# A change to a kernel

A Trainium2 kernel in raw Bass. Each change is traced through the code before it is run; then its result is given, and at the end why.

## The inputs

The reference program's inputs, by name, type and shape:

~~~text
x: float32 [16, 128, 512]
ctx_2048: float32 [16, 128, 512]
L0_xattn_w: float32 [512]
L0_xattn_u: float32 [512]
L0_ffn_gate_w: float32 [8, 512]
L0_ffn_expert_gate_w: float32 [8, 256, 512]
L0_ffn_expert_up_w: float32 [8, 256, 512]
L0_ffn_expert_down_w: float32 [8, 512, 256]
L0_ffn_shared_gate_w: float32 [1024, 512]
L0_ffn_shared_up_w: float32 [1024, 512]
L0_ffn_shared_down_w: float32 [512, 1024]
L0_ffn_shared_expert_gate_w: float32 [1, 512]
~~~

## The kernel

This version passes the check below. Parts that the changes do not touch are left out, as marked.

~~~python
from contextlib import ExitStack
import concourse.bass as bass
from concourse import mybir
F32, F16, I32, U32 = mybir.dt.float32, mybir.dt.float16, mybir.dt.int32, mybir.dt.uint32
ALU, ACT, AX = mybir.AluOpType, mybir.ActivationFunctionType, mybir.AxisListType
ds = bass.ds
P = 128
B, T, H = 16, 128, 512
E, IE, IS, TOPK = 8, 256, 1024, 2
HC = H // P
IC = IE // P
SU = IS // IE
NSLOT = (TOPK * B * T + E * (P - 1)) // P
GUW, DW = HC * 2 * IE, IC * H
UW = GUW + DW
LAG = 2
NX = LAG + 1
NB = 6
SPLIT0 = 1
XS = 1024.0
EPS = 1e-5
RN = E + 1
SHARED, ROUTER = E, E + 1
S_GU, S_D, TANH, KAPPA, YINV = range(5)
HI_LO = [(0, 0), (0, 1), (1, 0)]
WKV0 = E * UW
SH0 = WKV0 + 4 * 2 * H
N_EXP = SU * B
GATHERS = 4
PADS = B * T
LISTS = E * B
XW = H + E
TOP_STEPS, GATE_STEPS, NORM_STEPS, SCALE_STEPS = 5, 1, 4, 10
CONSTS, WKVC = 17, 6
LIST_STEPS, ZEROS, PROBS = 5, 5, 4
def wait_from(eng, sem, value):
    if not (isinstance(value, int) and value <= 0):
        eng.wait_ge(sem, value)
def span(ap, start, n):
    return ap[:, start:start + n] if isinstance(start, int) else ap[:, ds(start, n)]
def rows(dram, t):
    return dram[t * P:(t + 1) * P, :] if isinstance(t, int) else dram[ds(t * P, P), :]
def turns(eng, turn):
    for i in range(SPLIT0):
        turn(i)
    turn(SPLIT0, shared_split=True)
    turn(LAG, j=0, se=0)
    turn(LAG + 1, j=1, se=1, he=0)
    turn(LAG + 2, j=2, se=2, he=1, le=0)
    with eng.Fori(LAG + 3, LAG + E - 1) as i:
        turn(i, j=i - LAG, se=i - LAG, he=i - (LAG + 1), le=i - (LAG + 2))
    turn(LAG + E - 1, j=E - 1, he=E - 2, le=E - 3)
    turn(LAG + E, j=E, le=E - 2)
    with eng.Fori(LAG + E + 1, B - 2) as i:
        turn(i, j=i - LAG)
    turn(B - 2, j=B - 2 - LAG)
    turn(B - 1, j=B - 1 - LAG)
class Link:
    def __init__(self, eng, sem):
        self.eng, self.sem, self.n = eng, sem, 0
    def __call__(self, ins):
        self.n += 1
        ins.then_inc(self.sem, 1)
        self.eng.wait_ge(self.sem, self.n)
def build(nc, x, ctx_t, wu, wr, wgu, wd, out):
    ctx = ExitStack()
    with ctx:
        def sb(name, shape, dt=F32):
            return ctx.enter_context(nc.sbuf_tensor(name, shape, dt))
        def bank(name):
            return ctx.enter_context(nc.psum_tensor(name, [P, 512], F32))
        def sems(names):
            return [ctx.enter_context(nc.semaphore(n)) for n in names.split()]
        xn_dram = nc.dram_tensor("xn_rows", (B * T + P, XW), F32).ap()
        ids_dram = nc.dram_tensor("lists", ((LISTS + 1) * P, 1), I32).ap()
        ids_tiles = ids_dram.rearrange("(r p) a -> r (p a)", p=P)
        wall = sb("wall", [P, SH0 + SU * UW])
        wall16 = wall[:, :].bitcast(F16)
        xt = sb("xt", [P, NX * 2 * H], F16)
        xb, cb = sb("xb", [P, NB * XW]), sb("cb", [P, 2 * H])
        kb, yb, xnb = sb("kb", [P, H]), sb("yb", [P, H]), sb("xnb", [P, H])
        growth, decay = sb("growth", [P, HC * T]), sb("decay", [P, HC * T])
        th = [sb(f"th{i}", [P, IE]) for i in range(2)]
        hb = [sb(f"hb{i}", [P, IE]) for i in range(2)]
        hx = [sb(f"hx{i}", [P, 2 * IE], F16) for i in range(2)]
        junk = sb("junk", [P, GUW // 2], mybir.dt.bfloat16)
        ident, ones, tri = sb("ident", [P, P]), sb("ones", [P, P]), sb("tri", [P, P])
        wkvc, wu_sb = sb("wkvc", [P, 8, HC]), sb("wu_sb", [P, 2 * HC])
        wr_raw, wr_hl = sb("wr_raw", [P, HC * RN]), sb("wr_hl", [P, 2, HC * RN], F16)
        st6, mv, nrm = sb("st6", [P, 2, 6]), sb("mv", [P, 2, 2]), sb("nrm", [P, 2, 4])
        mhalf, warm = sb("mhalf", [P, 1]), sb("warm", [P, 1])
        ssq, ssqe = sb("ssq", [P, 2 * SU]), sb("ssqe", [P, 4])
        scw, scf, sci = sb("scw", [P, 2]), sb("scf", [P, 10]), sb("sci", [P, 9], I32)
        scl = sb("scl", [P, (E + 2) * 5])
        lgt, mx8, ix8 = sb("lgt", [P, RN]), sb("mx8", [P, 8]), sb("ix8", [P, 8], U32)
        sg = sb("sg", [P, 1])
        lga, mxa, chosen = sb("lga", [P, B * E]), sb("mxa", [P, B]), sb("chosen", [P, TOPK])
        gate = sb("gate", [P, B])
        ones2, mask, pos2 = sb("ones2", [P, TOPK, E]), sb("mask", [P, E]), sb("pos2", [P, TOPK, E])
        starts, counts, pos = sb("starts", [P, E]), sb("counts", [P, E]), sb("pos", [P, E])
        posf = sb("posf", [P, TOPK])
        posi, toki, listi = sb("posi", [P, TOPK], I32), sb("toki", [P, 1], I32), sb("listi", [P, 1], I32)
        eidi, idsi, wsl = sb("eidi", [P, NSLOT], I32), sb("idsi", [P, NSLOT], I32), sb("wsl", [P, NSLOT])
        iota8, iotaj, iotap = sb("iota8", [P, E]), sb("iotaj", [P, NSLOT]), sb("iotap", [P, 1])
        half_y = sb("half_y", [P, 1])
        def taken(n, at=[0]):
            at[0] += n
            return cb[:, at[0] - n:at[0]]
        r_d, r_sum, r_inv = taken(B * E), taken(B), taken(B)
        r_cnt, r_tiles, r_end, r_off = taken(E).bitcast(I32), taken(E), taken(E), taken(E)
        r_cmp, r_eid, r_row, r_one, r_of = taken(NSLOT * E), taken(NSLOT), taken(E), taken(E), taken(2)
        ids_back, ids_float = yb[0:NSLOT, 0:P].bitcast(I32), yb[0:NSLOT, P:2 * P]
        late = [(B - NB + k) % NB for k in range(NB)]
        xg = [xb[:, k * XW:(k + 1) * XW] for k in late[0:GATHERS]]
        ye = [xb[:, k * XW:k * XW + H] for k in late[GATHERS:]]
        xe = [kb[:, :].bitcast(F16), xnb[:, :].bitcast(F16)]
        KT, YT, XT, LG = bank("KT"), bank("YT"), bank("XT"), bank("LG")
        GU = [bank("GU0"), bank("GU1")]
        HT, DN = bank("HT"), bank("DN")
        small_ld, x_ld, c_ld, e_ld = sems("small_ld x_ld c_ld e_ld")
        sh_ld, sh_lo = sems("sh_ld0 sh_ld1 sh_ld2 sh_ld3"), sems("sh_lo0 sh_lo1 sh_lo2 sh_lo3")
        xn_st, out_st, added = sems("xn_st out_st added")
        consts, tables, tables_act = sems("consts tables tables_act")
        stat1, agg1, norm1, k_rdy, k_t, kp1, exps, v1, v2 = sems(
            "stat1 agg1 norm1 k_rdy k_t kp1 exps v1 v2")
        scans, nd, rcp, ymul, y_rdy, y_t, x1_rdy, stat2, agg2, norm2 = sems(
            "scans nd rcp ymul y_rdy y_t x1_rdy stat2 agg2 norm2")
        xn_rdy, xn_t, x_hi, x_lo, logits, lg_rdy, gate_tanh, top, gated = sems(
            "xn_rdy xn_t x_hi x_lo logits lg_rdy gate_tanh top gated")
        gu, tanh, a1, h_rdy, h_t, h_hi, h_lo, dn, dn_free = sems("gu tanh a1 h_rdy h_t h_hi h_lo dn dn_free")
        sq, sq_sum, sq_red, exponents, scale_step, w_hi, w_ws, w_lo = sems(
            "sq sq_sum sq_red exponents scale_step w_hi w_ws w_lo")
        token, masked, ranked, listed, scattered, probs_st, weighed, rt, rt_exp, rt_pos = sems(
            "token masked ranked listed scattered probs_st weighed rt rt_exp rt_pos")
        ids_zero, ids_zst, ids_ld, ids_f, ids_t, ids_rdy = sems("ids_zero ids_zst ids_ld ids_f ids_t ids_rdy")
        gather = sems("gather0 gather1 gather2 gather3")
        g_t, g_hi, g_lo, wr_lo, half_rdy, waited = sems("g_t g_hi g_lo wr_lo half_rdy waited")
        def wkv(t, r, n=1):
            if isinstance(t, int):
                return wall[:, WKV0 + ((t % 2) * 4 + r) * H:WKV0 + ((t % 2) * 4 + r + n) * H]
            return wall[:, ds((t % 2) * (4 * H) + (WKV0 + r * H), n * H)]
        def wkv_chunk(t, r, c):
            off = WKV0 + r * H + c * T
            if isinstance(t, int):
                return wall[:, (t % 2) * 4 * H + off:(t % 2) * 4 * H + off + T]
            return wall[:, ds((t % 2) * (4 * H) + off, T)]
        def part(buf, t):
            return buf[:, (t % 2) * H:(t % 2 + 1) * H] if isinstance(t, int) else buf[:, ds((t % 2) * H, H)]
        def xrow(t):
            return span(xb, (t % NB) * XW, H)
        def xt_row(t, lo):
            return span(xt, (t % NX) * (2 * H) + lo * H, H)
        def split(base, off, n):
            return wall16[:, 2 * base + off:2 * base + off + n] if isinstance(base, int) \
                else wall16[:, ds(base * 2 + off, n)]
        def gate_up(base, lo, c, n=1):
            return split(base, lo * GUW + c * 2 * IE, n * 2 * IE)
        def down(base, lo, c, n=1):
            return split(base, 2 * GUW + lo * DW + c * H, n * H)
        def scale(row, k):
            return span(scl, row * 5 + k, 1)
        def sh_base(s):
            return SH0 + s * UW
        def plain(eng):
            eng.sem_inc(waited, 1)
        block = ctx.enter_context(nc.Block())
        @block.sync
        def _(sp):
            def load_x(t):
                wait_from(sp, out_st, (t - (NB - 1)) * 16)
                plain(sp)
                wait_from(sp, x_ld, t * 16)
                plain(sp)
                sp.dma_start(xrow(t), rows(x, t)).then_inc(x_ld, 16)
            def load_ctx(t):
                wait_from(sp, y_rdy, t - 1)
                plain(sp)
                wait_from(sp, c_ld, t * 16)
                plain(sp)
                sp.dma_start(part(cb, t), rows(ctx_t, t)).then_inc(c_ld, 16)
            def store_xn(t):
                sp.wait_ge(xn_rdy, t + 1)
                plain(sp)
                sp.dma_start(rows(xn_dram, t)[:, 0:H], xnb[:]).then_inc(xn_st, 16)
            def store_sum(j):
                sp.wait_ge(dn_free, j + 1)
                plain(sp)
                wait_from(sp, out_st, j * 16)
                plain(sp)
                sp.dma_start(rows(out, j), xrow(j)).then_inc(out_st, 16)
            def load_expert(e):
                base = (e + 1) * UW
# ... lines 193 to 199 left out
                sp.dma_start(span(wall, base, GUW), src[0]).then_inc(e_ld, 16)
                sp.dma_start(span(wall, base + GUW, DW), src[1]).then_inc(e_ld, 16)
            sp.dma_start(wu_sb[:], wu).then_inc(small_ld, 16)
            sp.dma_start(wr_raw[:], wr).then_inc(small_ld, 16)
            load_x(0)
            load_ctx(0)
            sp.wait_ge(ids_zero, 2)
            sp.dma_start(ids_tiles[0:LISTS, :], xnb[:, 0:P].bitcast(I32)).then_inc(ids_zst, 16)
            sp.dma_start(ids_tiles[LISTS:LISTS + 1, :], xnb[0:1, 0:P].bitcast(I32)).then_inc(ids_zst, 16)
            sp.dma_start(xn_dram[PADS:PADS + P, 0:H], yb[:]).then_inc(ids_zst, 16)
            sp.dma_start(xn_dram[PADS:PADS + P, H:XW], yb[:, 0:E]).then_inc(ids_zst, 16)
            sp.dma_start(out[PADS:PADS + P, :], yb[:]).then_inc(ids_zst, 16)
            for s in range(SU):
                sp.dma_start(span(wall, (4 + s) * UW, GUW), wgu[E + s]).then_inc(sh_ld[s], 16)
                sp.dma_start(span(wall, (4 + s) * UW + GUW, DW), wd[E + s]).then_inc(sh_ld[s], 16)
                if s == 0:
                    load_x(1)
                    load_ctx(1)
                    load_x(2)
            load_expert(0)
            load_expert(1)
            def turn(i, j=None, se=None, he=None, le=None, shared_split=False):
                is_first, is_last = isinstance(i, int) and i == 0, isinstance(i, int) and i == B - 1
                if not is_first and not is_last:
                    load_ctx(i + 1)
                if se is not None and not (isinstance(se, int) and se < 2):
                    load_expert(se)
                if not is_first:
                    store_xn(i - 1)
                if j is not None and not (isinstance(j, int) and j == 0):
                    store_sum(j - 1)
                if not (isinstance(i, int) and (i == 0 or i >= B - 2)):
                    load_x(i + 2)
            turns(sp, turn)
            store_xn(B - 1)
            sp.wait_ge(y_rdy, B)
            load_expert(E - 1)
            store_sum(B - LAG - 1)
            sp.wait_ge(rt, PROBS)
            sp.dma_start(xn_dram[0:PADS, H:XW].rearrange("(t p) e -> p t e", p=P),
                         r_d.rearrange("p (t e) -> p t e", e=E)).then_inc(probs_st, 16)
            for j in range(B - LAG, B - 1):
                store_sum(j)
            store_sum(B - 1)
            sp.wait_ge(out_st, 16 * B)
            sp.wait_ge(added, 16 * NSLOT)
        @block.gpsimd
        def _(pool):
            link = Link(pool, consts)
            pool.memset(yb[:], 0.0).then_inc(ids_zero, 1)
            pool.iota(xnb[:, 0:P].bitcast(I32), [[1, P]], base=PADS, channel_multiplier=0).then_inc(ids_zero, 1)
            for buf in (ssq, ssqe, scf, sci):
                link(pool.memset(buf[:], 0))
            link(pool.memset(mhalf[:], -0.5))
            link(pool.memset(ones[:], 1.0))
            link(pool.memset(ident[:], 0.0))
            link(pool.affine_select(out=ident[:], in_=ident[:], compare_op=ALU.not_equal, fill=1.0,
                                    base=0, pattern=[[-1, P]], channel_multiplier=1))
            link(pool.affine_select(out=tri[:], in_=ones[:], compare_op=ALU.is_gt, fill=0.0,
                                    base=0, pattern=[[1, P]], channel_multiplier=-1))
            link(pool.iota(decay[:], [[0, HC], [1, T]], base=0, channel_multiplier=0,
                           allow_small_or_imprecise_dtypes=True))
            link(pool.iota(toki[:], [[0, 1]], base=0, channel_multiplier=1))
            for buf, pattern, channel in ((iota8, [[1, E]], 0), (iotaj, [[1, NSLOT]], 0), (iotap, [[0, 1]], 1),
                                          (starts, [[B * T, E]], 0), (counts, [[B * T, E]], 0)):
                link(pool.iota(buf[:], pattern, base=0, channel_multiplier=channel,
                               allow_small_or_imprecise_dtypes=True))
            link(pool.memset(warm[:], 0.0))
            assert link.n == CONSTS
            def norm(t, k, stats_rdy, steps, used):
                pool.wait_ge(stats_rdy, t + 1)
                wait_from(pool, used, t)
                plain(pool)
                nc.gpsimd.tensor_scalar(nrm[:, k, 0:1], mv[:, k, 1:2], EPS, None, ALU.add).then_inc(steps, 1)
                nc.gpsimd.tensor_scalar(nrm[:, k, 1:2], mv[:, k, 0:1], -1.0, None, ALU.mult).then_inc(steps, 1)
                pool.wait_ge(steps, t * NORM_STEPS + 2)
                nc.gpsimd.tensor_tensor(nrm[:, k, 2:3], nrm[:, k, 0:1], mhalf[:], ALU.pow).then_inc(steps, 1)
                pool.wait_ge(steps, t * NORM_STEPS + 3)
                nc.gpsimd.tensor_tensor(nrm[:, k, 3:4], nrm[:, k, 1:2], nrm[:, k, 2:3], ALU.mult).then_inc(steps, 1)
            def first_product(t):
                pool.wait_ge(c_ld, t * 16 + 16)
                pool.wait_ge(exps, t + 1)
                nc.gpsimd.tensor_tensor(wkv(t, 1), wkv(t, 0), part(cb, t), ALU.mult).then_inc(v1, 1)
            def second_product(t):
                nc.gpsimd.tensor_tensor(wkv(t, 3), wkv(t, 2), part(cb, t), ALU.mult).then_inc(v2, 1)
            def expert_lo(e, k):
                raw = (e + 1) * UW + k * (GUW // 2)
                hi, lo = (gate_up(e * UW, q, 0, HC) if k < 2 else down(e * UW, q, 0, IC) for q in range(2))
                if k == 0:
                    pool.wait_ge(w_ws, e * 3 + 3)
                if k < 2:
# ... lines 291 to 295 left out
            def scales(k, row):
                base = 0 if isinstance(k, int) and k == 0 else k * SCALE_STEPS + 1
                TS, n = nc.gpsimd.tensor_scalar, 0
                def step(ins, wait=True):
                    nonlocal n
                    n += 1
                    ins.then_inc(scale_step, 1)
                    if wait:
                        pool.wait_ge(scale_step, base + n)
                        plain(pool)
# ... lines 306 to 308 left out
                e_gu, e_d, h_gu, h_d, tmp = (scf[:, c:c + 1] for c in (0, 1, 2, 3, 9))
                step(TS(scf[:, 0:4], sci[:, 0:4], 1.0, None, ALU.mult))
                step(TS(scf[:, 4:6], scf[:, 2:4], -1.0, 205.0, ALU.mult, ALU.add), False)
                step(TS(field[TANH], h_gu, 38.0, None, ALU.add), False)
                step(TS(tmp, h_gu, 2.0, 83.0, ALU.mult, ALU.add), False)
                step(TS(field[YINV], e_gu, -84.0, None, ALU.add))
                step(nc.gpsimd.tensor_tensor(field[KAPPA], tmp, e_gu, ALU.subtract), False)
                step(nc.gpsimd.tensor_tensor(field[YINV], field[YINV], h_d, ALU.add))
                step(TS(field[YINV], field[YINV], 0.0, 254.0, ALU.max, ALU.min))
                step(TS(sci[:, 4:9], scf[:, 4:9], float(1 << 23), None, ALU.mult))
                step(pool.tensor_copy(span(scl, row * 5, 5).bitcast(I32), sci[:, 4:9]))
                assert n == SCALE_STEPS
            norm(0, 0, agg1, norm1, k_rdy)
            def scatter(t):
                if isinstance(t, int) and t == 0:
                    pool.wait_ge(ids_zst, ZEROS * 16)
                else:
                    pool.wait_ge(scattered, t * (TOPK * 16))
                    plain(pool)
                    pool.tensor_scalar(toki[:], toki[:], P, None, ALU.add).then_inc(token, 1)
                    pool.wait_ge(token, t)
                    plain(pool)
                pool.wait_ge(listed, t * LIST_STEPS + LIST_STEPS)
                plain(pool)
                for k in range(TOPK):
                    pool.indirect_dma_start(ids_dram, bass.IndirectOffsetOnAxis(ap=posi[:, k:k + 1], axis=0),
                                            toki[:], None).then_inc(scattered, 16)
            scales(0, ROUTER)
            nc.gpsimd.tensor_scalar(scale(ROUTER, YINV), scale(ROUTER, TANH), 2.0, None,
                                    ALU.mult).then_inc(scale_step, 1)
            def turn(i, j=None, se=None, he=None, le=None, shared_split=False):
                if not (isinstance(i, int) and i == B - 1):
                    norm(i + 1, 0, agg1, norm1, k_rdy)
                if not (isinstance(i, int) and i == 0):
                    norm(i - 1, 1, agg2, norm2, xn_rdy)
                first_product(i)
                second_product(i)
                if not (isinstance(i, int) and i < 4):
                    scatter(i - 4)
                if le is not None:
                    for k in range(3):
                        expert_lo(le, k)
                if se is not None:
                    scales(se + 2, se)
                if shared_split:
                    scales(1, SHARED)
            turns(pool, turn)
            norm(B - 1, 1, agg2, norm2, xn_rdy)
            for t in range(B - 4, B):
                scatter(t)
            scales(E + 1, E - 1)
            pool.wait_ge(scattered, TOPK * B * 16)
            pool.wait_ge(rt_pos, 2)
            pool.indirect_dma_start(ids_back, None, ids_tiles,
                                    bass.IndirectOffsetOnAxis(ap=listi[0:NSLOT, 0:1], axis=0)).then_inc(ids_ld, 16)
            pool.wait_ge(ids_rdy, 1)
            pool.wait_ge(xn_st, 16 * B)
            pool.wait_ge(probs_st, 16)
            pool.wait_ge(out_st, 16 * (B - 2))
            def gather_tile(j):
                r = j % GATHERS
                if j >= GATHERS:
                    pool.wait_ge(gather[r], j // GATHERS * 16)
                wait_from(pool, weighed, j - GATHERS + 1)
                pool.indirect_dma_start(xg[r], None, xn_dram, bass.IndirectOffsetOnAxis(ap=idsi[:, j:j + 1], axis=0)
                                        ).then_inc(gather[r], 16)
            def add_rows(j):
                pool.wait_ge(dn_free, j + (B + 1))
                wait_from(pool, added, j * 16)
                pool.indirect_dma_start(out, bass.IndirectOffsetOnAxis(ap=idsi[:, j:j + 1], axis=0), ye[j % 2], None,
                                        compute_op=ALU.add).then_inc(added, 16)
            for j in range(GATHERS + 1):
                gather_tile(j)
            pool.wait_ge(out_st, 16 * B)
            for j in range(GATHERS + 1, NSLOT):
                gather_tile(j)
                add_rows(j - (GATHERS + 1))
            for j in range(NSLOT - (GATHERS + 1), NSLOT):
                add_rows(j)
        @block.scalar
        def _(act):
            def square(src, junk, n, out1):
                nc.scalar.activation(junk, src, ACT.Square, accum_out=out1).then_inc(sq, 1)
            act.wait_ge(consts, CONSTS)
            nc.scalar.activation(warm[:], mhalf[:], ACT.Tanh).then_inc(tables_act, 1)
            act.wait_ge(tables, WKVC)
            nc.scalar.activation(wkvc[:, 6, :], wkvc[:, 5, :], ACT.Exp).then_inc(tables_act, 1)
            act.wait_ge(small_ld, 32)
            square(wr_raw[:], junk[:, 0:HC * RN], HC * RN, ssqe[:, 0:1])
            def first_norm(t):
                act.wait_ge(norm1, (t + 1) * NORM_STEPS)
                wait_from(act, k_t, t)
                plain(act)
                nc.scalar.activation(kb[:], xrow(t), ACT.Identity, bias=nrm[:, 0, 3:4],
                                     scale=nrm[:, 0, 2:3]).then_inc(k_rdy, 1)
            def second_norm(t):
                act.wait_ge(norm2, (t + 1) * NORM_STEPS)
                wait_from(act, xn_t, t)
                wait_from(act, xn_st, 16 * t)
                if isinstance(t, int) and t == 0:
                    act.wait_ge(ids_zst, ZEROS * 16)
                plain(act)
                nc.scalar.activation(xnb[:], xrow(t), ACT.Identity, bias=nrm[:, 1, 3:4],
                                     scale=nrm[:, 1, 2:3]).then_inc(xn_rdy, 1)
            def both_exps(t):
                act.wait_ge(kp1, t + 1)
                wait_from(act, ymul, t - 1)
                plain(act)
                for c in range(HC):
                    nc.scalar.activation(wkv_chunk(t, 2, c), wkv_chunk(t, 1, c), ACT.Exp, bias=wkvc[:, 4, c:c + 1])
                nc.scalar.activation(wkv(t, 0), wkv(t, 1), ACT.Exp).then_inc(exps, 1)
            def act_hi(t):
                act.wait_ge(xn_t, t + 1)
                if not isinstance(t, int) or t >= NX:
                    act.wait_ge(gu, (t - NX + 1) * SU)
                plain(act)
                nc.scalar.activation(xt_row(t, 0), XT[:], ACT.Copy, scale=XS).then_inc(x_hi, 1)
            def router_out(t):
                act.wait_ge(logits, t + 1)
                wait_from(act, top, t * TOP_STEPS)
                nc.scalar.activation(lgt[:], LG[:, 0:RN], ACT.Copy, scale=scale(ROUTER, YINV)).then_inc(lg_rdy, 1)
                act.wait_ge(lg_rdy, t + 1)
                wait_from(act, gated, t * GATE_STEPS)
                nc.scalar.activation(sg[:], lgt[:, E:E + 1], ACT.Tanh, scale=0.5).then_inc(gate_tanh, 1)
            def unit_tanh(n, par, row):
                act.wait_ge(gu, n + 1)
                wait_from(act, h_rdy, n - 1)
                plain(act)
                nc.scalar.activation(th[par][:], GU[par][:, 0:IE], ACT.Tanh, scale=scale(row, TANH)).then_inc(tanh, 1)
            def unit_hi(n, par):
                act.wait_ge(h_t, n + 1)
                wait_from(act, dn, n - 1)
                nc.scalar.activation(hx[par][:, 0:IE], HT[:, 0:IE], ACT.Copy).then_inc(h_hi, 1)
            def shared_square(s):
                act.wait_ge(sh_ld[s], 32)
                wait_from(act, sq_sum, 1)
                raw = (4 + s) * UW
                square(span(wall, raw, GUW), span(wall, sh_base(s), GUW), GUW, ssq[:, s:s + 1])
                square(span(wall, raw + GUW, DW), span(wall, sh_base(s) + GUW, DW), DW, ssq[:, SU + s:SU + s + 1])
            def shared_hi(s):
                raw = (4 + s) * UW
                act.wait_ge(scale_step, 2 * SCALE_STEPS + 1)
                nc.scalar.activation(gate_up(sh_base(s), 0, 0, HC), span(wall, raw, GUW), ACT.Copy,
                                     scale=scale(SHARED, S_GU)).then_inc(w_hi, 1)
                nc.scalar.activation(down(sh_base(s), 0, 0, IC), span(wall, raw + GUW, DW), ACT.Copy,
                                     scale=scale(SHARED, S_D)).then_inc(w_hi, 1)
            def expert_square(e, k):
                if k == 0:
                    act.wait_ge(e_ld, (e + 1) * 32)
                    plain(act)
                    act.wait_ge(sq_sum, e + 2)
                act.wait_ge(sq, e * 3 + (2 * SU + 1 + k))
                plain(act)
                n = GUW // 2
                square(span(wall, (e + 1) * UW + k * n, n), junk[:], n, ssqe[:, (0, 2, 1)[k]:(0, 2, 1)[k] + 1])
# ... lines 464 to 485 left out
                def square_(k):
                    if se is not None:
                        expert_square(se, k)
                def hi_part(k):
                    if he is not None:
                        expert_piece(he, k)
                def scaled(k):
                    if le is not None:
                        expert_piece(le, k)
# ... lines 495 to 534 left out
            def shared_tile(j, beside=lambda u: None):
                n = SU * j
                unit_hi(n - 1, 1)
                for u in range(SU):
                    unit_tanh(n + u, u % 2, SHARED)
                    beside(u)
                    if u < SU - 1:
                        unit_hi(n + u, u % 2)
# ... lines 543 to 553 left out
            def last_expert(u):
                if u == 1:
                    expert_piece(E - 1, 0)
                if u == 2:
                    expert_piece(E - 1, 1)
                    expert_piece(E - 1, 2)
# ... lines 560 to 564 left out
            def gathered_hi(j, r):
                act.wait_ge(g_t, j + 1)
                wait_from(act, gu, N_EXP + j - 1)
                nc.scalar.activation(xe[r][:, 0:H], XT[:], ACT.Copy, scale=XS).then_inc(g_hi, 1)
            def expert_unit(j, r, ahead=True):
                e = act.value_load(span(eidi[0:1, :], j, 1), min_val=0, max_val=E - 1)
                if ahead:
                    gathered_hi(j + 1, 1 - r)
                unit_hi(N_EXP + j - 1, (N_EXP + 1 + r) % 2)
                unit_tanh(N_EXP + j, (N_EXP + r) % 2, e)
            act.wait_ge(rt_pos, 2)
            gathered_hi(0, 0)
            expert_unit(0, 0)
            with act.Fori(0, (NSLOT - 3) // 2) as m:
                expert_unit(m * 2 + 1, 1)
                expert_unit(m * 2 + 2, 0)
            expert_unit(NSLOT - 2, 1)
            expert_unit(NSLOT - 1, 0, ahead=False)
            unit_hi(N_EXP + NSLOT - 1, 0)
        @block.tensor
        def _(pe):
            def transposes(dst, src, n, done):
                for c in range(n):
                    ins = nc.tensor.transpose(dst[:, c * P:(c + 1) * P], src[:, c * P:(c + 1) * P], ident[:])
                ins.then_inc(done, 1)
            def keys_t(t):
                pe.wait_ge(k_rdy, t + 1)
                wait_from(pe, kp1, t)
                transposes(KT, kb, HC, k_t)
            def y_back(t):
                pe.wait_ge(y_rdy, t + 1)
                wait_from(pe, x1_rdy, t)
                transposes(YT, yb, HC, y_t)
            def xn_t_(t):
                pe.wait_ge(xn_rdy, t + 1)
                wait_from(pe, x_lo, t)
                transposes(XT, xnb, HC, xn_t)
# ... lines 602 to 613 left out
            def sum_squares(k, squares, routed):
                pe.wait_ge(sq, squares)
                wait_from(pe, lg_rdy, routed)
                wait_from(pe, sq_red, k)
                if isinstance(k, int) and k == 1:
                    nc.tensor.matmul(LG[:, 0:2 * SU], ones[:], ssq[:], start=True, stop=True).then_inc(sq_sum, 1)
                    return
                nc.tensor.matmul(LG[:, 0:2], ones[:], ssqe[:, 0:2], start=True, stop=False)
                nc.tensor.matmul(LG[:, 0:2], ones[:], ssqe[:, 2:4], start=False, stop=True).then_inc(sq_sum, 1)
            def ranks(t):
                pe.wait_ge(masked, t * 2 + 2)
                pe.wait_ge(lg_rdy, t + 2 if not isinstance(t, int) else min(t + 2, B))
                nc.tensor.matmul(LG[:, 16:16 + E], tri[:], mask[:], start=True, stop=True)
                nc.tensor.matmul(LG[:, 16 + E:16 + 2 * E], ones[:], mask[:], start=True, stop=True).then_inc(ranked, 1)
            def products(par, lhs, base, first, last):
                for m in range(first, last):
                    c, (xp, wp) = m // 3, HI_LO[m % 3]
                    ins = nc.tensor.matmul(GU[par][:], lhs(xp, c), gate_up(base, wp, c), start=m == 0,
                                           stop=m == 3 * HC - 1)
                return ins
            def hidden_t(n, par):
                pe.wait_ge(h_rdy, n + 1)
                wait_from(pe, h_lo, n)
                transposes(HT, hb[par], IC, h_t)
            def down_products(n, par, base, start, stop, sums):
                pe.wait_ge(h_lo, n + 1)
                if start:
                    wait_from(pe, dn_free, sums)
                for m in range(3 * IC):
                    c, (hp, wp) = m // 3, HI_LO[m % 3]
                    ins = nc.tensor.matmul(DN[:], hx[par][:, hp * IE + c * P:hp * IE + (c + 1) * P],
                                           down(base, wp, c), start=start and m == 0, stop=stop and m == 3 * IC - 1)
                ins.then_inc(dn, 1)
# ... lines 647 to 657 left out
            def shared_down(j, u):
                return sh_base(u), u == 0, u == SU - 1, j
# ... lines 660 to 714 left out
            def last_steps(u):
                if u == 0:
                    pe.wait_ge(listed, (B - 1) * LIST_STEPS + 2)
                    sum_squares(1 + E, 2 * SU + 1 + 3 * E, B)
                if u == 2:
                    pe.wait_ge(ids_f, 1)
                    nc.tensor.transpose(KT[:, 0:NSLOT], ids_float, ident[0:NSLOT, 0:NSLOT]).then_inc(ids_t, 1)
            shared_units(B - LAG, last_of_mix)
            shared_units(B - LAG + 1, last_steps)
            def gathered_t(j, r):
                pe.wait_ge(gather[r], 16 * (j // GATHERS + 1) if isinstance(j, int)
                           else ((j - r) // GATHERS) * 16 + 16)
                wait_from(pe, g_lo, j)
                transposes(XT, xg[r], HC, g_t)
            def expert_of(j):
                return pe.value_load(span(eidi[0:1, :], j, 1), min_val=0, max_val=E - 1) * UW
            def expert_unit(j, r, ahead=True):
                base = expert_of(j)
# ... lines 733 to 742 left out
            for j in range(GATHERS):
                expert_unit(j, j)
            with pe.Fori(1, (NSLOT - GATHERS) // GATHERS + 1) as m:
                for r in range(GATHERS):
                    expert_unit(m * GATHERS + r, r)
            for j in range(NSLOT // GATHERS * GATHERS, NSLOT):
                expert_unit(j, j % GATHERS, ahead=j < NSLOT - 1)
            n = N_EXP + NSLOT
            down_products(n - 2, n % 2, expert_of(NSLOT - 2), True, True, B + NSLOT - 2)
            hidden_t(n - 1, (n - 1) % 2)
            down_products(n - 1, (n - 1) % 2, expert_of(NSLOT - 1), True, True, B + NSLOT - 1)
        @block.vector
        def _(dve):
            TT, STT = nc.vector.tensor_tensor, nc.vector.scalar_tensor_tensor
            def grid(ap):
                return ap.rearrange("p (c t) -> p c t", t=T)
            def keys(t):
                dve.wait_ge(k_t, t + 1)
                wait_from(dve, ymul, t - 1)
                TT(wkv(t, 1), KT[:], growth[:], ALU.subtract).then_inc(kp1, 1)
            def scan_e(t):
                dve.wait_ge(c_ld, t * 16 + 16)
                dve.wait_ge(v1, t + 1)
                nc.vector.tensor_tensor_scan(wkv(t, 0), decay[:], wkv(t, 0), 0.0, ALU.mult, ALU.add).then_inc(scans, 1)
            def scan_ev(t):
                nc.vector.tensor_tensor_scan(wkv(t, 1), decay[:], wkv(t, 1), 0.0, ALU.mult, ALU.add).then_inc(scans, 1)
            def add_now(t):
                dve.wait_ge(scans, t * 2 + 2)
                dve.wait_ge(v2, t + 1)
                now, before = grid(wkv(t, 2, 2))[:, :, 1:T], grid(wkv(t, 0, 2))[:, :, 0:T - 1]
                TT(now, now, before, ALU.add).then_inc(nd, 1)
            def reciprocals(t, first, n):
                if first == 0:
                    dve.wait_ge(nd, t + 1)
                for c in range(first, first + n):
                    a = wkv_chunk(t, 2, c)
                    nc.vector.reciprocal(a, a).then_inc(rcp, 1)
            def quotient(t):
                dve.wait_ge(rcp, t * HC + HC)
                wait_from(dve, y_t, t)
                if isinstance(t, int) and t == 0:
                    dve.wait_ge(ids_zst, ZEROS * 16)
                TT(yb[:], wkv(t, 3), wkv(t, 2), ALU.mult).then_inc(ymul, 1)
                dve.wait_ge(ymul, t + 1)
                nc.vector.tensor_scalar(grid(yb[:])[:, :, 0:1], grid(part(cb, t))[:, :, 0:1], 1.0, None,
                                        ALU.mult).then_inc(y_rdy, 1)
            def read_row(t, k, stat):
                plain(dve)
                nc.vector.bn_stats(st6[:, k, :], xrow(t)).then_inc(stat, 1)
            def mean_var(t, k, stat, agg, used):
                dve.wait_ge(stat, t + 1)
                wait_from(dve, used, t * NORM_STEPS)
                plain(dve)
                nc.vector.bn_aggr(mv[:, k, :], st6[:, k, :]).then_inc(agg, 1)
            def stats_and_residual(t1, t2):
# ... lines 798 to 800 left out
                if t2 is not None:
                    dve.wait_ge(y_t, t2 + 1)
                    TT(xrow(t2), YT[:], xrow(t2), ALU.add).then_inc(x1_rdy, 1)
                if t1 is not None:
                    mean_var(t1, 0, stat1, agg1, norm1)
# ... lines 806 to 809 left out
            def act_lo(t):
                dve.wait_ge(x_hi, t + 1)
                STT(xt_row(t, 1), XT[:], XS, xt_row(t, 0), ALU.mult, ALU.subtract).then_inc(x_lo, 1)
            def small_steps(t=None, l=None, k=None):
                TS, base = nc.vector.tensor_scalar, None if l is None else l * LIST_STEPS
                if t is not None:
                    dve.wait_ge(lg_rdy, t + 1)
                    plain(dve)
                    nc.vector.max(mx8[:], lgt[:, 0:E]).then_inc(top, 1)
                if k is not None:
                    if not isinstance(k, int) or k > 0:
                        dve.wait_ge(scale_step, k * SCALE_STEPS + 1)
                        plain(dve)
                    dve.wait_ge(sq_sum, k + 1)
                    plain(dve)
                    if isinstance(k, int) and k == 1:
                        ins = nc.vector.tensor_reduce(scw[:], LG[:, 0:2 * SU].rearrange("p (a s) -> p a s", s=SU),
                                                      AX.X, ALU.max)
                    else:
                        ins = nc.vector.tensor_copy(scw[:], LG[:, 0:2])
                    ins.then_inc(sq_red, 1)
                if l is not None:
                    dve.wait_ge(ranked, l + 1)
                    TT(pos[:], counts[:], LG[:, 16:16 + E], ALU.add).then_inc(listed, 1)
                if t is not None:
                    dve.wait_ge(top, t * TOP_STEPS + 1)
                    plain(dve)
                    nc.vector.max_index(ix8[:], mx8[:], lgt[:, 0:E]).then_inc(top, 1)
                if k is not None:
                    dve.wait_ge(sq_red, k + 1)
                    TS(sci[:, 0:2], scw[:].bitcast(I32), 23, None, ALU.logical_shift_right).then_inc(exponents, 1)
                if l is not None:
                    dve.wait_ge(listed, base + 1)
                    TT(counts[:], counts[:], LG[:, 16 + E:16 + 2 * E], ALU.add).then_inc(listed, 1)
                    TT(pos2[:], ones2[:], pos[:].unsqueeze(1).to_broadcast([P, TOPK, E]), ALU.mult).then_inc(listed, 1)
                if t is not None:
                    dve.wait_ge(gate_tanh, t + 1)
                    TS(span(gate, t, 1), sg[:], 1.0, half_y[:], ALU.add, ALU.mult).then_inc(gated, 1)
                if k is not None:
                    dve.wait_ge(exponents, k * 3 + 1)
                    TS(sci[:, 2:4], sci[:, 0:2], 1, None, ALU.add).then_inc(exponents, 1)
                if t is not None:
                    TS(span(lga, t * E, E), lgt[:, 0:E], 1.0, None, ALU.mult).then_inc(top, 1)
                    TS(span(mxa, t, 1), mx8[:, 0:1], 1.0, None, ALU.mult).then_inc(top, 1)
                if l is not None:
                    dve.wait_ge(listed, base + 3)
                    nc.vector.tensor_reduce(posf[:], pos2[:], AX.X, ALU.add).then_inc(listed, 1)
                if k is not None:
                    dve.wait_ge(exponents, k * 3 + 2)
                    TS(sci[:, 2:4], sci[:, 2:4], 1, None, ALU.logical_shift_right).then_inc(exponents, 1)
                if t is not None:
                    dve.wait_ge(top, t * TOP_STEPS + 2)
                    wait_from(dve, masked, t * 2)
                    TS(chosen[:], ix8[:, 0:TOPK], 1.0, None, ALU.mult).then_inc(top, 1)
                if l is not None:
                    dve.wait_ge(listed, base + 4)
                    wait_from(dve, scattered, l * (TOPK * 16))
                    TS(posi[:], posf[:], 1.0, None, ALU.mult).then_inc(listed, 1)
            def choices(t):
                dve.wait_ge(top, t * TOP_STEPS + TOP_STEPS)
                wait_from(dve, listed, t * LIST_STEPS)
                TT(ones2[:], iota8[:].unsqueeze(1).to_broadcast([P, TOPK, E]),
                   chosen[:].unsqueeze(2).to_broadcast([P, TOPK, E]), ALU.is_equal).then_inc(masked, 1)
                dve.wait_ge(masked, t * 2 + 1)
                TT(mask[:], ones2[:, 0, :], ones2[:, 1, :], ALU.add).then_inc(masked, 1)
            def shared_lo(s):
                raw, base = (4 + s) * UW, sh_base(s)
                dve.wait_ge(w_hi, 2 * s + 3)
                STT(gate_up(base, 1, 0, HC), span(wall, raw, GUW), scale(SHARED, S_GU), gate_up(base, 0, 0, HC),
                    ALU.mult, ALU.subtract)
                STT(down(base, 1, 0, IC), span(wall, raw + GUW, DW), scale(SHARED, S_D), down(base, 0, 0, IC),
                    ALU.mult, ALU.subtract).then_inc(sh_lo[s], 1)
# ... lines 882 to 891 left out
            def hidden(n, par, row):
                dve.wait_ge(tanh, n + 1)
                STT(th[par][:], th[par][:], 1.0, GU[par][:, 0:IE], ALU.add, ALU.mult).then_inc(a1, 1)
                dve.wait_ge(a1, n + 1)
                wait_from(dve, h_t, n - 1)
                STT(hb[par][:], th[par][:], scale(row, KAPPA), GU[par][:, IE:2 * IE], ALU.mult,
                    ALU.mult).then_inc(h_rdy, 1)
            def hidden_lo(n, par):
                dve.wait_ge(h_hi, n + 1)
                TT(hx[par][:, IE:2 * IE], HT[:, 0:IE], hx[par][:, 0:IE], ALU.subtract).then_inc(h_lo, 1)
            def accumulate(j):
                dve.wait_ge(gated, j * GATE_STEPS + GATE_STEPS)
                dve.wait_ge(dn, j * SU + SU)
                STT(xrow(j), DN[:], span(gate, j, 1), xrow(j), ALU.mult, ALU.add).then_inc(dn_free, 1)
            dve.wait_ge(consts, CONSTS)
            stats_and_residual(0, None)
            dve.wait_ge(small_ld, 32)
            link = Link(dve, tables)
            w, u = wu_sb[:, 0:HC], wu_sb[:, HC:2 * HC]
            k_ = [wkvc[:, r, :] for r in range(8)]
            link(nc.vector.tensor_scalar(k_[0], w, 0.0, None, ALU.max))
            link(nc.vector.tensor_scalar(k_[1], k_[0], -1.0, None, ALU.mult))
            link(TT(k_[2], u, k_[1], ALU.max))
            link(TT(k_[3], k_[1], k_[2], ALU.subtract))
            link(TT(k_[4], u, k_[0], ALU.add))
            link(nc.vector.tensor_scalar(k_[5], w, 0.0, None, ALU.min))
            assert link.n == WKVC
            dve.wait_ge(tables_act, 2)
            for c in range(HC):
# ... lines 921 to 975 left out
            def shared_tile(j, beside=lambda u: None):
                n = SU * j
                hidden_lo(n - 1, 1)
                for u in range(SU):
                    hidden(n + u, u % 2, SHARED)
                    if u == 1:
                        accumulate(j - 1)
                    beside(u)
                    if u < SU - 1:
                        hidden_lo(n + u, u % 2)
            def last_of_mix(u):
                if u == 0:
                    stats_and_residual(None, B - 1)
                    choices(B - 3)
                if u == 1:
                    small_steps(t=B - 2)
                    act_lo(B - 1)
                    small_steps(l=B - 3)
                    choices(B - 2)
                if u == 2:
                    small_steps(t=B - 1, l=B - 2)
                    choices(B - 1)
                if u == 3:
                    probabilities()
                    small_steps(l=B - 1)
            step = Link(dve, rt)
            def probabilities():
                r3 = r_d.rearrange("p (t e) -> p t e", e=E)
                dve.wait_ge(top, TOP_STEPS * B)
                step(TT(r3, lga[:, :].rearrange("p (t e) -> p t e", e=E),
                        mxa[:].unsqueeze(2).to_broadcast([P, B, E]), ALU.subtract))
                dve.wait_ge(rt_exp, 1)
                step(nc.vector.tensor_reduce(r_sum, r3, AX.X, ALU.add))
                step(nc.vector.reciprocal(r_inv, r_sum))
                step(TT(r3, r3, r_inv.unsqueeze(2).to_broadcast([P, B, E]), ALU.mult))
                assert step.n == PROBS
            def tiles_of_lists():
                TS = nc.vector.tensor_scalar
                dve.wait_ge(listed, LIST_STEPS * B)
                step(TT(r_one, counts[:], starts[:], ALU.subtract))
                step(TS(r_cnt, r_one, float(P - 1), None, ALU.add))
                step(TS(r_cnt, r_cnt, P.bit_length() - 1, None, ALU.logical_shift_right))
                step(nc.vector.tensor_copy(r_tiles, r_cnt))
                step(nc.vector.tensor_tensor_scan(r_end, ones[:, 0:E], r_tiles, 0.0, ALU.mult, ALU.add))
                step(TT(r_off, r_end, r_tiles, ALU.subtract))
                step(TS(r_one, r_end, iotap[:], None, ALU.is_le))
                step(nc.vector.tensor_reduce(r_of[:, 0:1], r_one, AX.X, ALU.add))
                step(TS(r_of[:, 0:1], r_of[:, 0:1], float(E - 1), None, ALU.min))
                step(TS(r_one, iota8[:], r_of[:, 0:1], None, ALU.is_equal))
                step(STT(r_row, iota8[:], float(B), r_off, ALU.mult, ALU.subtract))
                step(TT(r_row, r_row, r_one, ALU.mult))
                step(nc.vector.tensor_reduce(r_of[:, 1:2], r_row, AX.X, ALU.add))
                step(TS(listi[:], r_of[:, 1:2], iotap[:], float(LISTS), ALU.add, ALU.min))
                step(TT(r_cmp.rearrange("p (j e) -> p j e", e=E), iotaj[:].unsqueeze(2).to_broadcast([P, NSLOT, E]),
                        r_end.unsqueeze(1).to_broadcast([P, NSLOT, E]), ALU.is_ge))
                step(nc.vector.tensor_reduce(r_eid, r_cmp.rearrange("p (j e) -> p j e", e=E), AX.X, ALU.add))
                TS(eidi[:], r_eid, float(E - 1), None, ALU.min).then_inc(rt_pos, 2)
            shared_tile(B - LAG, last_of_mix)
            def route_ends(u):
                if u == 0:
                    small_steps(k=E + 1)
                    tiles_of_lists()
                if u == 1:
                    dve.wait_ge(ids_ld, 16)
                    nc.vector.tensor_copy(ids_float, ids_back).then_inc(ids_f, 1)
                if u == 2:
                    dve.wait_ge(ids_t, 1)
                    nc.vector.tensor_copy(idsi[:], KT[:, 0:NSLOT]).then_inc(ids_rdy, 1)
                if u == 3:
                    last_expert_lo(0)
            shared_tile(B - LAG + 1, route_ends)
            last_expert_lo(1)
            def gathered_lo(j, r):
                dve.wait_ge(g_hi, j + 1)
                STT(xe[r][:, H:2 * H], XT[:], XS, xe[r][:, 0:H], ALU.mult, ALU.subtract).then_inc(g_lo, 1)
            def expert_rows(j, r):
                e = dve.value_load(span(eidi[0:1, :], j, 1), min_val=0, max_val=E - 1)
                if isinstance(j, int) and j < 2:
                    dve.wait_ge(out_st, 16 * B)
                else:
                    dve.wait_ge(added, j * 16 - 16)
                dve.wait_ge(weighed, j + 1)
                dve.wait_ge(dn, j + (N_EXP + 1))
                nc.vector.tensor_scalar(ye[r], DN[:], scale(e, YINV), span(wsl, j, 1), ALU.mult,
                                        ALU.mult).then_inc(dn_free, 1)
            def expert_unit(j, q, ahead=True):
                r = q % 2
                e = dve.value_load(span(eidi[0:1, :], j, 1), min_val=0, max_val=E - 1)
                if ahead:
                    gathered_lo(j + 1, 1 - r)
                hidden_lo(N_EXP + j - 1, 1 - r)
                nc.vector.tensor_scalar(span(wsl, j, 1), span(xg[q], e + H, 1), 1.0, None,
                                            ALU.mult).then_inc(weighed, 1)
                if isinstance(j, int) and j == 1:
                    accumulate(B - 1)
                if not (isinstance(j, int) and j < 2):
                    expert_rows(j - 2, r)
                hidden(N_EXP + j, r, e)
            dve.wait_ge(rt_pos, 2)
            gathered_lo(0, 0)
            for j in range(GATHERS):
                expert_unit(j, j)
            with dve.Fori(1, (NSLOT - GATHERS) // GATHERS + 1) as m:
                for q in range(GATHERS):
                    expert_unit(m * GATHERS + q, q)
            for j in range(NSLOT // GATHERS * GATHERS, NSLOT):
                expert_unit(j, j % GATHERS, ahead=j < NSLOT - 1)
            expert_rows(NSLOT - 2, NSLOT % 2)
            hidden_lo(N_EXP + NSLOT - 1, 0)
            expert_rows(NSLOT - 1, (NSLOT - 1) % 2)
def kernel(**inputs):
    import numpy as np
    from concourse import bacc
    from concourse.bass_utils import run_bass_kernel_spmd
    def halves(gate, up):
        both = np.stack([gate.reshape(-1, IE, HC, P), up.reshape(-1, IE, HC, P)], axis=1)
        return both.transpose(0, 4, 3, 1, 2).reshape(-1, P, GUW)
    def downs(w):
        return w.reshape(-1, H, IC, P).transpose(0, 3, 2, 1).reshape(-1, P, DW)
    a = {n: np.asarray(v) for n, v in inputs.items()}
    ffn = {n[len("L0_ffn_"):]: v for n, v in a.items() if n.startswith("L0_ffn_")}
    wr = np.concatenate([ffn["gate_w"], ffn["shared_expert_gate_w"]], axis=0)
    arrays = {
        "x": a["x"].reshape(B * T, H),
        "ctx_t": a["ctx_2048"].reshape(B, T, HC, P).transpose(0, 3, 2, 1).reshape(B * P, HC * T),
        "wu": np.concatenate([a["L0_xattn_w"].reshape(HC, P).T, a["L0_xattn_u"].reshape(HC, P).T], axis=1),
# ... lines 1102 to 1109 left out
    aps = {n: nc.dram_tensor(n, v.shape, F32, kind="ExternalInput").ap() for n, v in arrays.items()}
    out = nc.dram_tensor("out", (B * T + P, H), F32, kind="ExternalOutput").ap()
# ... lines 1112 to 1115 left out
~~~

## The check

Each version is built for the chip and then run in the instruction-level simulator with its race detector on. The run must end, and the outputs must be finite and agree with the reference within bounds. A version can fail by a data race, a semaphore race, a deadlock, NaN or inf, wrong values, a read of memory that it has not written, or a refusal by the build. The simulator fills memory that was never written with NaN and refuses most reads of bytes that still belong to an earlier tile. The race detector takes semaphore waits and drains, with what follows from them, as order. Queue order serves between TensorE's matmuls and transposes, except in the row-tile case below; on another engine it does not order a compute instruction's write after an earlier compute instruction's read, whatever the distance. It also counts as data races, when nothing orders them, two engines on one PSUM bank and 32-partition quadrant, reads included; two matmuls from different row tiles of one tiling mode into one bank and quadrant; and two Pool instructions in which different Q7 cores both read or both write the same 16 partitions, the cores being counted from each operand's start partition. A wait on an engine's compute instruction covers its earlier compute instructions. Most reads of SBUF or PSUM bytes last written under another tensor's name are refused, padding included.

## Change 1, to the kernel above

~~~diff
--- before.py
+++ after.py
@@ -33,6 +33,7 @@
 TOP_STEPS, GATE_STEPS, NORM_STEPS, SCALE_STEPS = 5, 1, 4, 10
 CONSTS, WKVC = 17, 6
 LIST_STEPS, ZEROS, PROBS = 5, 5, 4
+WAIT_STEPS = 10
 def wait_from(eng, sem, value):
     if not (isinstance(value, int) and value <= 0):
         eng.wait_ge(sem, value)
@@ -101,6 +102,7 @@
         posf = sb("posf", [P, TOPK])
         posi, toki, listi = sb("posi", [P, TOPK], I32), sb("toki", [P, 1], I32), sb("listi", [P, 1], I32)
         eidi, idsi, wsl = sb("eidi", [P, NSLOT], I32), sb("idsi", [P, NSLOT], I32), sb("wsl", [P, NSLOT])
+        before_i = sb("before_i", [P, 2 * NSLOT], I32)
         iota8, iotaj, iotap = sb("iota8", [P, E]), sb("iotaj", [P, NSLOT]), sb("iotap", [P, 1])
         half_y = sb("half_y", [P, 1])
         def taken(n, at=[0]):
@@ -119,7 +121,8 @@
         HT, DN = bank("HT"), bank("DN")
         small_ld, x_ld, c_ld, e_ld = sems("small_ld x_ld c_ld e_ld")
         sh_ld, sh_lo = sems("sh_ld0 sh_ld1 sh_ld2 sh_ld3"), sems("sh_lo0 sh_lo1 sh_lo2 sh_lo3")
-        xn_st, out_st, added = sems("xn_st out_st added")
+        xn_st, out_st = sems("xn_st out_st")
+        added, waits_rdy = sems("added_even added_odd"), sems("waits_rdy")[0]
         consts, tables, tables_act = sems("consts tables tables_act")
         stat1, agg1, norm1, k_rdy, k_t, kp1, exps, v1, v2 = sems(
             "stat1 agg1 norm1 k_rdy k_t kp1 exps v1 v2")
@@ -242,7 +245,8 @@
                 store_sum(j)
             store_sum(B - 1)
             sp.wait_ge(out_st, 16 * B)
-            sp.wait_ge(added, 16 * NSLOT)
+            for r in range(2):
+                sp.wait_ge(added[r], 16 * ((NSLOT + 1 - r) // 2))
         @block.gpsimd
         def _(pool):
             link = Link(pool, consts)
@@ -374,9 +378,17 @@
                                         ).then_inc(gather[r], 16)
             def add_rows(j):
                 pool.wait_ge(dn_free, j + (B + 1))
-                wait_from(pool, added, j * 16)
+                if j == 1:
+                    pool.wait_ge(waits_rdy, WAIT_STEPS)
+                    pool.wait_ge(added[0], 16)
+                if j > 1:
+                    for r in range(2):
+                        earlier = pool.value_load(before_i[0:1, r * NSLOT + j:r * NSLOT + j + 1],
+                                                  min_val=16, max_val=16 * ((NSLOT + 1) // 2))
+                        pool.wait_ge(added[r], earlier)
+                        plain(pool)
                 pool.indirect_dma_start(out, bass.IndirectOffsetOnAxis(ap=idsi[:, j:j + 1], axis=0), ye[j % 2], None,
-                                        compute_op=ALU.add).then_inc(added, 16)
+                                        compute_op=ALU.add).then_inc(added[j % 2], 16)
             for j in range(GATHERS + 1):
                 gather_tile(j)
             pool.wait_ge(out_st, 16 * B)
@@ -1030,11 +1042,26 @@
                         r_end.unsqueeze(1).to_broadcast([P, NSLOT, E]), ALU.is_ge))
                 step(nc.vector.tensor_reduce(r_eid, r_cmp.rearrange("p (j e) -> p j e", e=E), AX.X, ALU.add))
                 TS(eidi[:], r_eid, float(E - 1), None, ALU.min).then_inc(rt_pos, 2)
+            def earlier_adds():
+                TS, wait_step = nc.vector.tensor_scalar, Link(dve, waits_rdy)
+                cmp = r_cmp.rearrange("p (j e) -> p j e", e=E)
+                padded = before_i[:, 0:NSLOT].bitcast(F32)
+                wait_step(TT(padded, cmp[:, :, E - 1], iotaj[:], ALU.mult))
+                wait_step(TT(cmp, cmp, r_end.unsqueeze(1).to_broadcast([P, NSLOT, E]), ALU.mult))
+                wait_step(nc.vector.tensor_reduce(r_eid, cmp, AX.X, ALU.max))
+                wait_step(TT(r_eid, r_eid, padded, ALU.max))
+                for r in range(2):
+                    halved = before_i[:, r * NSLOT:(r + 1) * NSLOT]
+                    wait_step(TS(halved, r_eid, 1.0 - r, None, ALU.add))
+                    wait_step(TS(halved, halved, 1, None, ALU.logical_shift_right))
+                    wait_step(TS(halved, halved, 16.0, 16.0, ALU.mult, ALU.max))
+                assert wait_step.n == WAIT_STEPS
             shared_tile(B - LAG, last_of_mix)
             def route_ends(u):
                 if u == 0:
                     small_steps(k=E + 1)
                     tiles_of_lists()
+                    earlier_adds()
                 if u == 1:
                     dve.wait_ge(ids_ld, 16)
                     nc.vector.tensor_copy(ids_float, ids_back).then_inc(ids_f, 1)
@@ -1052,8 +1079,10 @@
                 e = dve.value_load(span(eidi[0:1, :], j, 1), min_val=0, max_val=E - 1)
                 if isinstance(j, int) and j < 2:
                     dve.wait_ge(out_st, 16 * B)
+                elif isinstance(j, int):
+                    dve.wait_ge(added[r], 16 * (j // 2))
                 else:
-                    dve.wait_ge(added, j * 16 - 16)
+                    dve.wait_ge(added[r], (j - r) * 8)
                 dve.wait_ge(weighed, j + 1)
                 dve.wait_ge(dn, j + (N_EXP + 1))
                 nc.vector.tensor_scalar(ye[r], DN[:], scale(e, YINV), span(wsl, j, 1), ALU.mult,
~~~

### Trace

1. The hunks in order.
 - `WAIT_STEPS = 10`, a constant.
 - `before_i`, a new SBUF tensor [128, 78] I32.
 - The semaphore `added` becomes a list `added_even`, `added_odd`; `waits_rdy` is new.
 - SP's final wait now covers both members of `added`.
 - `add_rows(j)`: the wait on `added >= 16*j` becomes fixed waits at j == 1 and register-valued waits from `before_i` at j > 1. The accumulate increments `added[j % 2]`.
 - `earlier_adds()` is new on the Vector engine: it writes `before_i`, rewrites `r_cmp` and `r_eid`, and is called after `tiles_of_lists()`.
 - `expert_rows` waits on `added[r]` instead of `added`.

2. Sizes. NSLOT = (4096 + 1016) // 128 = 39. Even slots 0..38 number 20, odd slots 1..37 number 19. SP waits for 16*((40 - 0)//2) = 320 and 16*((40 - 1)//2) = 304. These are the exact totals, so the end neither hangs nor finishes early.

3. Space. UW = 3072 and SH0 = 24576 + 4096 = 28672, so `wall` is 40960 floats = 163840 B. Adding in bytes: `xt` 6144, `xb` 12480, `cb` 4096, `kb/yb/xnb` 6144, `growth/decay` 4096, `th/hb/hx` 6144, `junk` 2048, three squares 1536: 206528. The small tensors from `wkvc` to `half_y` come to 2580, giving 209108. `before_i` adds 312: 209420. The usable space is about 208 KiB. Rounding each tensor up to 32 B costs about 500 B more. It fits.

4. Are the buffers of `earlier_adds` live elsewhere? `r_cmp`, `r_eid` and `r_end` are columns of `cb` (561 of 1024 used), disjoint from `r_d`, which the `probs_st` DMA reads. No context load remains: `tiles_of_lists` has already written the same columns. `before_i` columns 0..38 are used first as F32 through a bitcast of the same tensor, then as I32, so they are written before every read under that name.

5. Order inside `earlier_adds`. The instruction in front, `TS(eidi[:], r_eid, ...)`, has no wait after it and reads `r_eid`. Does the later write of `r_eid` race with it? The first step writes only `padded`, and its `Link` waits on its own increment, which covers the earlier `TS`. The write of `r_eid` comes two steps later, so that closes. Every other pair (`cmp` read then rewritten in place, `padded` read by the fourth step and then overwritten by `halved`) has a `Link` wait between. Steps: 4 + 2*3 = 10, equal to `WAIT_STEPS`.

6. Operands. All are SBUF tensors starting at partition 0, so the quadrant hazard does not arise. `cmp[:, :, E - 1]` is [128, 39], matching `iotaj`. The shift acts on an I32 tensor with an integer immediate, and the product and max on small integers are exact in fp32, which the Trainium skill states holds below 2^24.

7. Values. `cmp[j, e]` is 1 where j >= r_end[e]. Times `r_end` and maximised over e, it gives the end of the last finished expert, hence the first slot of slot j's expert. With r_end = 4, 9, ...: j = 2 gives 0, j = 4 gives 4, j = 8 gives 4, j = 9 gives 9. For an unused slot `cmp[:, :, E-1]` is 1, so `padded` = j and the max is j. Column r = 0 is (before + 1) >> 1, the number of even slots below before; r = 1 is before >> 1, the number of odd ones. For before = 9: 5 (0, 2, 4, 6, 8) and 4 (1, 3, 5, 7). Times 16, at least 16; the largest is 19*16 = 304, within `max_val` 320.

8. Can the floor of 16 hang? It applies only for j > 1, when adds 0 and 1 are already issued, each bringing 16 to its semaphore. A larger value counts only slots below before <= j, all issued earlier on the same queue. Nothing circular appears. At j = 1, `waits_rdy` is met by Vector work placed at `u == 0` of `route_ends`, which does not wait on the adds.

9. Can two DMAs in flight fill one semaphore? The DMA page of the Trainium skill warns that increments of two DMAs in flight on one semaphore can satisfy a count before the first has landed. So: can adds j and j + 2 both be in flight? Add j + 2 waits `dn_free >= j + 2 + 17`, incremented by `expert_rows(j + 2)`, which first waits `added[r]`. First trip: j = 2 in the `Fori`, r = 0: (2 - 0)*8 = 16, add 0 landed. j = 3, r = 1: 16, add 1. Middle: j = 21, r = 1: 160, ten odd adds 1..19. Last: j = 37 uses `r = NSLOT % 2` = 1 and 16*18 = 288, odd adds 1..35; j = 38 uses 16*19 = 304, even adds 0..36. Adds of one parity are therefore strictly serial, and 16*n means exactly the first n have landed. No semaphore race follows. The same waits free `ye[r]` before it is rewritten, which closes the buffer question left by the removed total order.

10. The riskiest point: adds j and j + 1 of one expert now overlap on `out`, and the skill says an accumulate beside another access of the same bytes loses updates. Do their rows meet? Top-2 choices of a token name different experts, so each token sits once in an expert's list. Padding entries PADS + p occur only where a list's tile is not filled, the last tile of that expert, so full tiles hold none. The next expert's first tile, which may share tokens or padding rows, waits for every slot below its start. Unused slots, all on the list row `LISTS` with the same 128 padding rows, wait for all j earlier ones. Slots 0 and 1 are ordered by `pool.wait_ge(added[0], 16)`. Overlapping rows are always ordered.

11. Could the detector take an indirect DMA as touching all of `out`? In `scatter(t)` the two DMAs for k = 0, 1 write `ids_dram` with nothing between them, and that version passes, so judgement by whole tensor is contradicted for scatters. For accumulates this is an inference; some doubt stays.

12. The Pool's reads of `before_i`: `value_load` first runs at j = 2, after `pool.wait_ge(waits_rdy, WAIT_STEPS)` at j = 1 on the same sequencer, and nobody writes `before_i` afterwards. There are 74 unrolled loads, each used by one wait; the register allocator handles short lives, though its limit is not shown. The left-out lines are not known to use `added`; every printed use is converted. Semaphores remain near 90.

13. Forecast: a pass. The riskiest new access is the overlap of two accumulates into `out`, closed by `pool.wait_ge(added[r], earlier)` together with the disjoint rows of one expert, and the count is made exact by `dve.wait_ge(added[r], (j - r) * 8)`. The remaining risk is the detector's view of concurrent indirect accumulates.

Verdict before the run: it passes the check (chance of passing: 86 in 100).

### Result

The version passed the check. It also gave the right result on a Trainium2 chip.

## Why change 1 passed

A near version failed with a data race:

~~~text
RaceCondition: Single-core race (core 0)
READ(out) without proper synchronization with prior op WRITE(out) that updates added_odd to 304, but this READ only waited on added_odd >= 288. Both are SDMA packets (numbered per (queue, engine) ring, over the whole run, in the order their producers registered them): prior is packet #109 on SWDGE queue 0 (qPoolDynamic) engine 0; current is packet #110 on SWDGE queue 0 (qPoolDynamic) engine 0: same ring (engine 0), but no packet from #109 up to (not including) #110 carries DMB, and a bit on the later packet itself orders nothing before it. Remedy: DMB on the earlier packet (or one between them [cut]
[cut]
~~~

From that version to this one:

~~~diff
--- before.py
+++ after.py
@@ -34,5 +34,5 @@
 CONSTS, WKVC = 17, 6
 LIST_STEPS, ZEROS, PROBS = 5, 5, 4
-WAIT_STEPS = 8
+WAIT_STEPS = 10
 def wait_from(eng, sem, value):
     if not (isinstance(value, int) and value <= 0):
@@ -1046,6 +1046,9 @@
                 TS, wait_step = nc.vector.tensor_scalar, Link(dve, waits_rdy)
                 cmp = r_cmp.rearrange("p (j e) -> p j e", e=E)
+                padded = before_i[:, 0:NSLOT].bitcast(F32)
+                wait_step(TT(padded, cmp[:, :, E - 1], iotaj[:], ALU.mult))
                 wait_step(TT(cmp, cmp, r_end.unsqueeze(1).to_broadcast([P, NSLOT, E]), ALU.mult))
                 wait_step(nc.vector.tensor_reduce(r_eid, cmp, AX.X, ALU.max))
+                wait_step(TT(r_eid, r_eid, padded, ALU.max))
                 for r in range(2):
                     halved = before_i[:, r * NSLOT:(r + 1) * NSLOT]
~~~

The weakest place is the tail of unused slots. `add_rows` no longer waits for every earlier add: besides those that its `dn_free` wait brings (up to j - 2), it waits for the adds below the start of the slot's expert. That is sound for full tiles of one expert, whose rows are distinct. It is unsound for unused slots, whose lists all hold the same padding rows, `PADS` to `PADS + 127`.

The line `padded = cmp[:, :, E - 1] * iotaj` (in code, `TT(padded, cmp[:, :, E - 1], iotaj[:], ALU.mult)`), with `TT(r_eid, r_eid, padded, ALU.max)`, gives an unused slot j the value j. Slot 38 then waits for 304 on both semaphores, so add 37 has landed.

The near version lacks those two steps (hence 8 instead of 10). There an unused slot's waits from `before_i` reach only up to `r_end` of the last expert. Its message shows a read of `out` that waited for `added_odd >= 288` while the prior write brings 304. The 19th odd add is slot 37, so the reader is add 38; that both slots were unused is likely, as the message gives no rows.

The deciding rule is on the DMA page: an accumulate beside another access of the same bytes needs the earlier DMA's semaphore, and sharing one queue is no substitute for it. The message agrees. The near version on a chip: not run.

The trace in hindsight. Step 10 decided it: it names the shared padding rows and says unused slots wait "for all j earlier ones"; step 7 derives that value from `padded`. Step 10 contains one false statement: "Unused slots, all on the list row `LISTS`". The code takes `min(112 - r_off + p, 128)` for expert 7, so an unused slot gets row `LISTS` only when p exceeds that expert's first slot by at least 16; otherwise it gets a later row of expert 7's list. Those rows carry the same initial fill, so the conclusion stands. Step 11 rested on an inference; the pass settles it for this checker, since at least 32 used tiles over 8 experts force overlapping adds of one expert. Step 12's register limit is also settled by the build.

To carry over. When a total order of accumulating DMAs is relaxed to an order by group, check which rows the unused or padding entries name, and that each such entry still waits for every earlier add to those rows.
